# A change to a kernel

A Trainium2 kernel in Tile for eight cores. Each change is traced through the code before it is run; then its result is given, and at the end why.

## The inputs

From the reference program:

~~~python
kernel_name = 'mk_adj_ffn_d1_adj_r2_54eb05'
~~~

The reference program's inputs, by name, type and shape, before any split over the cores:

~~~text
x: bfloat16 [1354, 256]
adj: bfloat16 [1354, 1354]
L0_gnn_Wq: bfloat16 [256, 2048]
L0_gnn_Wk: bfloat16 [256, 2048]
L0_gnn_Wv: bfloat16 [256, 2048]
L0_gnn_Wout: bfloat16 [2048, 256]
L0_ffn_Wg: bfloat16 [256, 8]
L0_ffn_bg: bfloat16 [8]
L0_ffn_W1: bfloat16 [8, 256, 1024]
L0_ffn_b1: bfloat16 [8, 1024]
L0_ffn_W2: bfloat16 [8, 1024, 256]
L0_ffn_b2: bfloat16 [8, 256]
~~~

## The kernel

This version passes the check below.

~~~python
import concourse.bass as bass
from concourse import mybir
BF = mybir.dt.bfloat16
F32 = mybir.dt.float32
ALU = mybir.AluOpType
ACTF = mybir.ActivationFunctionType
AX = mybir.AxisListType
ET = mybir.EngineType
N = 1354
D = 256
T = 170
MT = 11
NQ = 8 * T
KW = 1366
TS = (96, 74)
T0 = (0, 96)
EPS = 1e-5
def input_shard_spec():
    return {"L0_gnn_Wout": (("core_a", "core_b", "hbm"), None)}
def kernel(tc, ins, outs):
    nc = tc.nc
    groups = [list(range(8))]
    x, adj = ins["x"], ins["adj"]
    out = outs[0]
    pid = nc.partition_id()
    s0 = pid * 169 + pid // 4
    off = 6 - (pid % 4) * 2
    with (
        tc.sbuf_pool(name="const", bufs=1) as cst,
        tc.sbuf_pool(name="regA", bufs=1) as ra,
        tc.sbuf_pool(name="regB", bufs=1) as rb,
        tc.sbuf_pool(name="wff", bufs=1) as wf,
        tc.sbuf_pool(name="sm", bufs=1) as sm,
        tc.psum_pool(name="ps", bufs=1) as psp,
        tc.manual_schedule(engines={ET.PE, ET.Activation, ET.DVE, ET.SP, ET.Pool}),
    ):
        count = [0]
        def ptile(shape, dt, bank):
            count[0] += 1
            return psp.tile(shape, dt, name=f"ps{count[0]}", offset=2048 * bank)
        idb = cst.tile([128, 128], BF, name="idb")
        idf = cst.tile([128, 128], F32, name="idf")
        for t in (idb, idf):
            nc.gpsimd.memset(t[:], 0.0)
            nc.gpsimd.affine_select(out=t[:], in_=t[:], pattern=[[-1, 128]], compare_op=ALU.not_equal,
                                    fill=1.0, base=0, channel_multiplier=1)
        iot = cst.tile([128, 8], F32, name="iot")
        nc.gpsimd.iota(iot[:], pattern=[[1, 8]], base=0, channel_multiplier=0, allow_small_or_imprecise_dtypes=True)
        nhalf = cst.tile([128, 2], F32, name="nhalf")
        nc.vector.memset(nhalf[:], -0.5)
        onesf = cst.tile([1, 128], F32, name="onesf")
        nc.vector.memset(onesf[:], 1.0)
        scr = cst.tile([1, 8], F32, name="scr")
        nc.vector.memset(scr[:], 0.0)
        z16 = cst.tile([128, 176], BF, name="z16")
        nc.vector.memset(z16[:], 0.0)
        z10 = cst.tile([80, TS[1]], BF, name="z10")
        nc.vector.memset(z10[:], 0.0)
        wqkv = [ra.tile([128, 2, 2048], BF, name="w" + "qkv"[i], offset=8192 * i) for i in range(3)]
        nms = ["L0_gnn_Wq", "L0_gnn_Wk", "L0_gnn_Wv"]
        def load_w(eng, i, k):
            eng.dma_start(out=wqkv[i][:, k, :], in_=ins[nms[i]][128 * k : 128 * k + 128, :])
        wj = cst.tile([128, 512], BF, name="wj")
        nc.vector.memset(wj[:], 0.0)
        load_w(nc.scalar, 0, 0)
        nc.scalar.activation(out=scr[:, 0:1], in_=scr[:, 1:2], func=ACTF.Exp)
        xt = [sm.tile([TS[i], D], BF, name=f"x{i}") for i in range(2)]
        for i in range(2):
            nc.sync.dma_start(out=xt[i][:], in_=x[bass.ds(s0 + T0[i], TS[i]), :])
        adjS = rb.tile([86, 2, 1408], BF, name="adjS", offset=3 * 5504)
        AR = (86, 84)
        for h in range(2):
            nc.sync.dma_start(out=adjS[0 : AR[h], h, 0:N], in_=adj[bass.ds(s0 + 86 * h, AR[h]), :])
        load_w(nc.sync, 0, 1)
        for i in (1, 2):
            for k in range(2):
                load_w(nc.sync, i, k)
        wo = cst.tile([128, 2, D], BF, name="wo")
        nc.sync.dma_start(out=wo[:], in_=ins["L0_gnn_Wout"].rearrange("(k p) d -> p k d", p=128))
        wg = cst.tile([128, 2, 8], BF, name="wg")
        nc.sync.dma_start(out=wg[:], in_=ins["L0_ffn_Wg"].rearrange("(k p) e -> p k e", p=128))
        b1n = cst.tile([64, 128], BF, name="b1n")
        nc.sync.dma_start(out=b1n[:], in_=ins["L0_ffn_b1"].rearrange("e (f p) -> (e f) p", p=128))
        b2s = cst.tile([8, D], BF, name="b2s")
        nc.sync.dma_start(out=b2s[:], in_=ins["L0_ffn_b2"][:, :])
        bgs = cst.tile([1, 8], BF, name="bgs")
        nc.sync.dma_start(out=bgs[:], in_=ins["L0_ffn_bg"].rearrange("(o e) -> o e", o=1))
        qkv = [[rb.tile([128, KW], BF, name="qkv"[i] + f"T{dh}", offset=5504 * i + 2752 * dh) for dh in range(2)] for i in range(3)]
        qT, kT, vT = qkv
        vo = cst.tile([128, MT, D + 1], BF, name="vo")
        nc.gpsimd.memset(adjS[:, :, N:1408], 0.0)
        for dh in range(2):
            nc.gpsimd.memset(kT[dh][:, 1348:KW], 0.0)
        nc.gpsimd.memset(vo[:, :, D : D + 1], 1.0)
        nc.gpsimd.memset(vo[64:128, 10, 0:D], 0.0)
        ve1 = sm.tile([128, 2], F32, name="ve1")
        nc.vector.memset(ve1[:], 1.0)
        rs1 = sm.tile([128, 2], F32, name="rs1")
        mv1 = []
        for i, p in enumerate(TS):
            st = sm.tile([p, 6], F32, name=f"st{i}")
            nc.vector.bn_stats(out=st[:], in_=xt[i][:])
            mv = sm.tile([p, 2], F32, name=f"mv{i}")
            nc.vector.bn_aggr(out=mv[:], in_=st[:])
            nc.vector.tensor_scalar(out=ve1[:p, i : i + 1], in0=mv[:, 1:2], scalar1=EPS, scalar2=None, op0=ALU.add)
            mv1.append(mv)
        nc.gpsimd.tensor_tensor(out=rs1[:], in0=ve1[:], in1=nhalf[:], op=ALU.pow)
        with nc.allow_low_precision("0/1 selection"):
            nc.vector.tensor_reduce(out=z16[:, 80:96], in_=idb[:].rearrange("k (r a) -> k a r", a=16), axis=AX.X, op=ALU.add)
            nc.vector.tensor_reduce(out=z10[:, 64:74], in_=idb[0:80, 0:80].rearrange("k (r a) -> k a r", a=10), axis=AX.X, op=ALU.add)
        xn1 = []
        for i, p in enumerate(TS):
            xn = sm.tile([p, D], BF, name=f"xn{i}")
            nc.vector.tensor_scalar(out=xn[:], in0=xt[i][:], scalar1=mv1[i][:, 0:1], scalar2=rs1[:p, i : i + 1], op0=ALU.subtract, op1=ALU.mult)
            xn1.append(xn)
        amx = sm.tile([86, 2], F32, name="amx")
        junk = sm.tile([86, N], BF, name="junk")
        for h in range(2):
            nc.scalar.activation(out=junk[0 : AR[h], :], in_=adjS[0 : AR[h], h, 0:N], func=ACTF.Abs, accum_out=amx[0 : AR[h], h : h + 1])
        gown = sm.tile([128, MT, T], BF, name="gown")
        gall = sm.tile([128, 8, MT * T], BF, name="gall")
        xnT = cst.tile([128, 2, T], BF, name="xnT")
        def xn_transpose(i):
            p = TS[i]
            pt = ptile([128, 2, 96], BF, 6 + i)
            for k in range(2):
                nc.tensor.transpose(out=pt[:, k, :p], in_=xn1[i][:, 128 * k : 128 * k + 128], identity=idb[:p, :p])
            nc.vector.tensor_copy(xnT[:, :, T0[i] : T0[i] + p], pt[:, :, :p])
        def adj_transpose(lo, hi, bank):
            pt = ptile([128, 6, T], BF, bank)
            for m in range(lo, hi):
                for h in range(2):
                    nc.tensor.transpose(out=pt[:, m - lo, 86 * h : 86 * h + AR[h]], in_=adjS[0 : AR[h], h, 128 * m : 128 * m + 128],
                                        identity=idb[: AR[h], : AR[h]])
            ge = sm.tile([128, 6, T], BF, name=f"ge{lo}")
            nc.scalar.activation(out=ge[:, : hi - lo, :], in_=pt[:, : hi - lo, :], func=ACTF.Exp, scale=2.0)
            nc.vector.scalar_tensor_tensor(out=gown[:, lo:hi, :], in0=pt[:, : hi - lo, :], scalar=0.0, in1=ge[:, : hi - lo, :],
                                           op0=ALU.not_equal, op1=ALU.mult)
        wps = ptile([128, 512], F32, 5)
        for _ in range(9):
            nc.tensor.matmul(wps[:], lhsT=wj[:, 0:128], rhs=wj[:], start=True, stop=True)
        xn_transpose(0)
        xn_transpose(1)
        for h in range(2):
            nc.vector.tensor_scalar(out=adjS[0 : AR[h], h, N : N + 1], in0=amx[0 : AR[h], h : h + 1], scalar1=0.0, scalar2=None, op0=ALU.is_equal)
        adj_transpose(0, 6, 4)
        adj_transpose(6, 11, 3)
        osb = sm.tile([128, 10, D], BF, name="osb")
        osl = sm.tile([80, D], BF, name="osl")
        rcv = [sm.tile([128, 4, D], BF, name="rcv0"), sm.tile([128, 2, D], BF, name="rcv3"), sm.tile([128, 4, D], BF, name="rcv1"), sm.tile([80, D], BF, name="rcv2")]
        fin = [sm.tile([TS[i], D], BF, name=f"fin{i}") for i in range(2)]
        fall = [sm.tile([TS[i], 8, D], BF, name=f"fall{i}") for i in range(2)]
        with tc.collective(replica_groups=groups, shared_outs=[gall[:]] + [t[:] for t in rcv + fall], sems=7) as cc:
            inc = cc.remote_dma_broadcast_einops(gall[:], gown[:].rearrange("p m t -> p (m t)"), remote_sem=cc.sems[0], repeat="R p f -> S p R f")
            gtrig = cc.last_trigger
            cc.wait_inc(cc.sems[0], inc, acquire=[gall[:]])
            w1 = [wf.tile([128, 2, 1024], BF, name=f"w1_{e}") for e in range(8)]
            w2 = [wf.tile([128, 8, D], BF, name=f"w2_{e}") for e in range(8)]
            for e in range(8):
                ld = nc.sync.dma_start(out=w1[e][:], in_=ins["L0_ffn_W1"][e].rearrange("(k p) f -> p k f", p=128))
                if e == 0:
                    tc.add_manual_dep(ld.ins, gtrig.ins.name, mybir.DependencyInfo(mybir.DependencyClass.Sync, mybir.DependencyReason.DATA), reason="after the broadcast")
                nc.sync.dma_start(out=w2[e][:], in_=ins["L0_ffn_W2"][e].rearrange("(f p) d -> p f d", p=128))
            def project(ps, i, dh, c0, c1):
                for c in range(c0, c1):
                    for k in range(2):
                        o = 512 * (c // 3 - c0 // 3) + (c % 3) * T
                        nc.tensor.matmul(ps[:, o : o + T], lhsT=wqkv[i][:, k, 256 * c + 128 * dh : 256 * c + 128 * dh + 128],
                                         rhs=xnT[:, k, :], start=(k == 0), stop=(k == 1))
            def shifted(i, dh):
                return qkv[i][dh][:, bass.ds(off, 1360)].rearrange("p (n c) -> p c n", c=8)
            for i in range(2):
                for dh in range(2):
                    ps = ptile([128, 1536], F32, 3 * dh)
                    project(ps, i, dh, 0, 8)
                    cp = nc.vector.tensor_copy if dh else nc.scalar.copy
                    dst = shifted(i, dh)
                    cp(dst[:, 0:6, :].rearrange("p (b c) n -> p b c n", b=2),
                       ps[:, 0:1024].rearrange("p (b x) -> p b x", b=2)[:, :, 0:510].rearrange("p b (c n) -> p b c n", c=3))
                    cp(dst[:, 6:8, :], ps[:, 1024:1364].rearrange("p (c n) -> p c n", c=2))
            def v_unit(u):
                dh, b = u // 3, u % 3
                c0, c1 = 3 * b, min(3 * b + 3, 8)
                ps = ptile([128, 512], F32, 6 + u % 2)
                project(ps, 2, dh, c0, c1)
                nc.vector.tensor_copy(shifted(2, dh)[:, c0:c1, :], ps[:, 0 : (c1 - c0) * T].rearrange("p (c n) -> p c n", n=T))
            def vo_unit(u):
                ps = ptile([128, 2, D], F32, 6 + u % 2)
                ms = [m for m in (2 * u, 2 * u + 1) if m < MT]
                for i, m in enumerate(ms):
                    p = 128 if m < 10 else 74
                    for dh in range(2):
                        nc.tensor.matmul(ps[:p, i, :], lhsT=vT[dh][:, 6 + 128 * m : 6 + 128 * m + p], rhs=wo[:, dh, :],
                                         start=(dh == 0), stop=(dh == 1))
                p = 128 if u < 5 else 74
                nc.vector.tensor_copy(vo[:p, ms[0] : ms[-1] + 1, 0:D], ps[:p, 0 : len(ms), :])
            g4 = gall[:].rearrange("p r (m t) -> p r m t", t=T)
            PT = []
            def scores(m):
                p = 128 if m < 10 else 75
                ps = ptile([128, 1536], F32, 3 * (m % 2))
                for dh in range(2):
                    for n0 in (0, 512, 1024):
                        n1 = min(n0 + 512, N)
                        nc.tensor.matmul(ps[:p, n0:n1], lhsT=kT[dh][:, 6 + 128 * m : 6 + 128 * m + p], rhs=qT[dh][:, 6 + n0 : 6 + n1],
                                         start=(dh == 0), stop=(dh == 1))
                pt = ra.tile([128, NQ], BF, name=f"P{m}", offset=2752 * m)
                main = pt[:p, 0:1280].rearrange("p (j h r a) -> p h r j a", j=10, h=2, r=4)
                last = pt[:p, 1280:NQ].rearrange("p (h r a) -> p h r a", h=2, r=4)
                src = ps[:p, 0:N].rearrange("p (h x) -> p h x", h=2)[:, :, 0:676].rearrange("p h (r t) -> p h r t", t=169)
                srl = ps[:p, 160 : 160 + N].rearrange("p (h x) -> p h x", h=2)[:, :, 0:676].rearrange("p h (r t) -> p h r t", t=169)
                nc.scalar.activation(out=main, in_=src[:, :, :, 0:160].rearrange("p h r (j a) -> p h r j a", a=16), func=ACTF.Exp, scale=1.0 / 16)
                nc.scalar.activation(out=last, in_=srl[:, :, :, 0:10], func=ACTF.Exp, scale=1.0 / 16)
                PT.append(pt)
            def times_adj(m):
                p = 128 if m < 10 else 75
                pt = PT[m]
                mj = pt[:p, 0:1280].rearrange("p (j r a) -> p j r a", j=10, r=8)
                nc.vector.tensor_tensor(out=mj, in0=mj, in1=g4[:p, :, m, 0:160].rearrange("p r (j a) -> p j r a", a=16), op=ALU.mult)
                lj = pt[:p, 1280:NQ].rearrange("p (r a) -> p r a", r=8)
                nc.vector.tensor_tensor(out=lj, in0=lj, in1=g4[:p, :, m, 160:170], op=ALU.mult)
            v_unit(0)
            v_unit(1)
            for m in range(4):
                scores(m)
                v_unit(2 + m)
            scores(4)
            vo_unit(0)
            scores(5)
            vo_unit(1)
            scores(6)
            vo_unit(2)
            scores(7)
            vo_unit(3)
            times_adj(0)
            times_adj(1)
            scores(8)
            vo_unit(4)
            times_adj(2)
            times_adj(3)
            scores(9)
            vo_unit(5)
            times_adj(4)
            times_adj(5)
            scores(10)
            for m in range(6, MT):
                times_adj(m)
            wgf = cst.tile([128, 2, 8], F32, name="wgf")
            nc.vector.tensor_copy(wgf[:], wg[:])
            bgf = cst.tile([1, 8], F32, name="bgf")
            nc.vector.tensor_copy(bgf[:], bgs[:])
            b1T = cst.tile([128, 64], F32, name="b1T")
            b1p = ptile([128, 64], BF, 7)
            nc.tensor.transpose(out=b1p[:], in_=b1n[:], identity=idb[:64, :64])
            nc.vector.tensor_copy(b1T[:], b1p[:])
            nc.scalar.activation(out=scr[:, 2:3], in_=scr[:, 1:2], func=ACTF.Gelu)
            rc = cst.tile([128, MT], F32, name="rc")
            def attend(j):
                a = 16 if j < 10 else 10
                ps = ptile([128, D + 1], F32, j % 4)
                for m in range(MT):
                    p = 128 if m < 10 else 75
                    nc.tensor.matmul(ps[: 8 * a, :], lhsT=PT[m][:p, 128 * j : 128 * j + 8 * a], rhs=vo[:p, m, :],
                                     start=(m == 0), stop=(m == MT - 1))
                nc.vector.reciprocal(rc[: 8 * a, j : j + 1], ps[: 8 * a, D : D + 1])
                dst = osb[:, j, :] if j < 10 else osl[:]
                nc.scalar.mul(dst, ps[: 8 * a, 0:D], rc[: 8 * a, j : j + 1])
            def send(i, dst, src):
                inc = cc.remote_dma_broadcast_einops(dst, src, remote_sem=cc.sems[i], rearrange="R (S a) f -> S (R a) f")
                cc.wait_inc(cc.sems[i], inc, acquire=[dst])
            x2T = [cst.tile([128, 2, TS[i]], BF, name=f"x2T{i}") for i in range(2)]
            x2Tf = [cst.tile([128, 2, TS[i]], F32, name=f"x2Tf{i}") for i in range(2)]
            wbc = [cst.tile([128, 8, TS[i]], BF, name=f"wbc{i}") for i in range(2)]
            wT = [cst.tile([8, TS[i]], BF, name=f"wT{i}") for i in range(2)]
            base, xn2 = [None, None], [None, None]
            x1s, mvs, rss = [None, None], [None, None], [None, None]
            def head_sum(i):
                p = TS[i]
                ps = ptile([128, D], F32, 4)
                tiles = [(rcv[0], 4), (rcv[1], 2)] if i == 0 else [(rcv[2], 4)]
                j = 0
                for rt, nj in tiles:
                    for jj in range(nj):
                        nc.tensor.matmul(ps[:p, :], lhsT=z16[:, 80 - 16 * j : 80 - 16 * j + p], rhs=rt[:, jj, :], start=(j == 0), stop=(i == 0 and j == 5))
                        j += 1
                if i == 1:
                    nc.tensor.matmul(ps[:p, :], lhsT=z10[:, :], rhs=rcv[3][:], start=False, stop=True)
                x1 = sm.tile([p, D], F32, name=f"x1{i}")
                nc.vector.tensor_tensor(out=x1[:], in0=ps[:p, :], in1=xt[i][:], op=ALU.add)
                st = sm.tile([p, 6], F32, name=f"st2{i}")
                nc.vector.bn_stats(out=st[:], in_=x1[:])
                mv = sm.tile([p, 2], F32, name=f"mv2{i}")
                nc.vector.bn_aggr(out=mv[:], in_=st[:])
                ve = sm.tile([p, 1], F32, name=f"ve2{i}")
                nc.vector.tensor_scalar(out=ve[:], in0=mv[:, 1:2], scalar1=EPS, scalar2=None, op0=ALU.add)
                rs = sm.tile([p, 1], F32, name=f"rs2{i}")
                nc.gpsimd.tensor_tensor(out=rs[:], in0=ve[:], in1=nhalf[:p, 0:1], op=ALU.pow)
                x1s[i], mvs[i], rss[i] = x1, mv, rs
            def normalise(i):
                p = TS[i]
                xn = sm.tile([p, D], F32, name=f"xm{i}")
                nc.vector.tensor_scalar(out=xn[:], in0=x1s[i][:], scalar1=mvs[i][:, 0:1], scalar2=rss[i][:], op0=ALU.subtract, op1=ALU.mult)
                b = sm.tile([p, D], F32, name=f"base{i}")
                nc.gpsimd.tensor_tensor(out=b[:], in0=x1s[i][:], in1=xn[:], op=ALU.add)
                base[i], xn2[i] = b, xn
            def tok_transpose(i):
                p = TS[i]
                pt = ptile([128, 2, 96], F32, 5)
                for k in range(2):
                    nc.tensor.transpose(out=pt[:, k, :p], in_=xn2[i][:, 128 * k : 128 * k + 128], identity=idf[:p, :p])
                nc.scalar.copy(x2T[i][:], pt[:, :, :p])
                nc.vector.tensor_copy(x2Tf[i][:], pt[:, :, :p])
            gw = [None, None]
            tops = [None, None]
            def gate(i):
                p = TS[i]
                lg = ptile([128, 8], F32, 6)
                for k in range(2):
                    nc.tensor.matmul(lg[:p, :], lhsT=x2Tf[i][:, k, :], rhs=wgf[:, k, :], start=(k == 0), stop=False)
                nc.tensor.matmul(lg[:p, :], lhsT=onesf[:, :p], rhs=bgf[:], start=False, stop=True)
                l = sm.tile([p, 8], F32, name=f"l{i}")
                nc.vector.tensor_copy(l[:], lg[:p, :])
                m8 = sm.tile([p, 8], F32, name=f"m8{i}")
                nc.vector.max(out=m8[:], in_=l[:])
                df = sm.tile([p, 1], F32, name=f"df{i}")
                nc.vector.tensor_tensor(out=df[:], in0=m8[:, 0:1], in1=m8[:, 1:2], op=ALU.subtract)
                th = sm.tile([p, 1], F32, name=f"th{i}")
                nc.scalar.activation(out=th[:], in_=df[:], func=ACTF.Tanh, scale=0.5)
                ix = sm.tile([p, 8], mybir.dt.uint32, name=f"ix{i}")
                nc.vector.max_index(out=ix[:], in_max=m8[:], in_values=l[:])
                ixf = sm.tile([p, 2], F32, name=f"ixf{i}")
                nc.vector.tensor_copy(ixf[:], ix[:, 0:2])
                tops[i] = (th, ixf)
            def gate_weights(i):
                p = TS[i]
                th, ixf = tops[i]
                w12 = sm.tile([p, 2], F32, name=f"w12{i}")
                nc.vector.tensor_scalar(out=w12[:, 0:1], in0=th[:], scalar1=0.5, scalar2=0.5, op0=ALU.mult, op1=ALU.add)
                nc.vector.tensor_scalar(out=w12[:, 1:2], in0=th[:], scalar1=-0.5, scalar2=0.5, op0=ALU.mult, op1=ALU.add)
                wa = sm.tile([p, 8], F32, name=f"wa{i}")
                nc.vector.tensor_scalar(out=wa[:], in0=iot[:p, :], scalar1=ixf[:, 0:1], scalar2=w12[:, 0:1], op0=ALU.is_equal, op1=ALU.mult)
                wb = sm.tile([p, 8], F32, name=f"wb{i}")
                nc.vector.tensor_scalar(out=wb[:], in0=iot[:p, :], scalar1=ixf[:, 1:2], scalar2=w12[:, 1:2], op0=ALU.is_equal, op1=ALU.mult)
                w = sm.tile([p, 8], BF, name=f"gw{i}")
                nc.vector.tensor_tensor(out=w[:], in0=wa[:], in1=wb[:], op=ALU.add)
                gw[i] = w
            def gate_bcast(i):
                p = TS[i]
                for q in range(2):
                    pw = ptile([128, 4, 96], F32, 4 + q)
                    for e in range(4):
                        nc.tensor.matmul(pw[:, e, :p], lhsT=gw[i][:, 4 * q + e : 4 * q + e + 1].broadcast_to([p, 128]), rhs=idb[:p, :p], start=True, stop=True)
                    nc.scalar.copy(wbc[i][:, 4 * q : 4 * q + 4, :], pw[:, :, :p])
                pw = ptile([8, 96], BF, 6)
                nc.tensor.transpose(out=pw[:, :p], in_=gw[i][:], identity=idb[:p, :p])
                nc.scalar.copy(wT[i][:], pw[:, :p])
            acc = [None, None]
            hs, hws = {}, {}
            units = [(i, e) for i in range(2) for e in range(8)]
            both = ptile([128, 512], F32, 7)
            def up(u):
                i, e = units[u]
                p = TS[i]
                ps = ptile([128, 2, 512], F32, 2 * (u % 2))
                for f in range(8):
                    for k in range(2):
                        nc.tensor.matmul(ps[:, f // 4, (f % 4) * p : (f % 4) * p + p], lhsT=w1[e][:, k, 128 * f : 128 * f + 128],
                                         rhs=x2T[i][:, k, :], start=(k == 0), stop=(k == 1))
                h = rb.tile([128, 8, 96], BF, name=f"h{u % 2}", offset=1536 * (u % 2), tag=f"h{u % 2}")
                nc.vector.tensor_tensor(out=h[:, :, :p].rearrange("p (b f) t -> p b f t", b=2),
                                        in0=ps[:, :, 0 : 4 * p].rearrange("p b (f t) -> p b f t", f=4),
                                        in1=b1T[:, 8 * e : 8 * e + 8].rearrange("p (b f) -> p b f", b=2).unsqueeze(3).broadcast_to([128, 2, 4, p]), op=ALU.add)
                g = rb.tile([128, 8, 96], BF, name=f"g{u % 2}", offset=1536 * (2 + u % 2), tag=f"g{u % 2}")
                nc.scalar.activation(out=g[:, :, :p], in_=h[:, :, :p], func=ACTF.Gelu)
                hs[u] = g
            def weigh(u):
                i, e = units[u]
                p = TS[i]
                hw = rb.tile([128, 8, 96], BF, name=f"hw{u % 3}", offset=1536 * (4 + u % 3), tag=f"hw{u % 3}")
                nc.vector.tensor_tensor(out=hw[:, :, :p], in0=hs[u][:, :, :p], in1=wbc[i][:, e, :].unsqueeze(1).broadcast_to([128, 8, p]), op=ALU.mult)
                hws[u] = hw
            def down(u):
                i, e = units[u]
                p = TS[i]
                if e == 0:
                    acc[i] = both[:, 192 * i : 192 * i + 192].rearrange("p (k t) -> p k t", k=2)
                for f in range(8):
                    for dh in range(2):
                        nc.tensor.matmul(acc[i][:, dh, :p], lhsT=w2[e][:, f, 128 * dh : 128 * dh + 128], rhs=hws[u][:, f, :p],
                                         start=(e == 0 and f == 0 and dh == 0), stop=(e == 7 and f == 7), skip_group_check=True)
                if e == 0:
                    for dh in range(2):
                        nc.tensor.matmul(acc[i][:, dh, :p], lhsT=b2s[:, 128 * dh : 128 * dh + 128], rhs=wT[i][:], start=False, stop=False, skip_group_check=True)
            def finish(i):
                p = TS[i]
                mo = sm.tile([128, 2, 96], BF, name=f"mo{i}")
                nc.scalar.copy(mo[:, :, :p], acc[i][:, :, :p])
                pt = ptile([96, 2, 128], BF, 6)
                for k in range(2):
                    nc.tensor.transpose(out=pt[:p, k, :], in_=mo[:, k, :p], identity=idb[:, :])
                nc.vector.tensor_tensor(out=fin[i][:], in0=pt[:p].rearrange("p k d -> p (k d)"), in1=base[i][:], op=ALU.add)
                inc = cc.remote_dma_broadcast_einops(fall[i][:].rearrange("p r d -> p r d"), fin[i][:], remote_sem=cc.sems[4 + i], repeat="R p f -> S p R f")
                cc.wait_inc(cc.sems[4 + i], inc, acquire=[fall[i][:]])
                ov = out.rearrange("(h x) d -> h x d", h=2)
                rows = ov[:, 0:676, :].rearrange("h (r t) d -> t h r d", t=169)
                if i == 0:
                    for hf in range(2):
                        nc.sync.dma_start(out=rows[0:p, hf], in_=fall[i][:, 4 * hf : 4 * hf + 4, :])
                else:
                    nc.sync.dma_start(out=rows[96:169, 0], in_=fall[i][0:73, 0:4, :])
                    nc.scalar.dma_start(out=rows[96:169, 1], in_=fall[i][0:73, 4:8, :])
                    nc.sync.dma_start(out=ov[0, 676:677, :], in_=fall[i][73:74, 3, :])
                    nc.scalar.dma_start(out=ov[1, 676:677, :], in_=fall[i][73:74, 7, :])
            def flat(ap):
                return ap.rearrange("p j d -> p (j d)")
            for j in range(4):
                attend(j)
            send(1, flat(rcv[0][:]), flat(osb[:, 0:4, :]))
            attend(4)
            attend(5)
            send(6, flat(rcv[1][:]), flat(osb[:, 4:6, :]))
            attend(6)
            attend(7)
            head_sum(0)
            attend(8)
            normalise(0)
            attend(9)
            send(2, flat(rcv[2][:]), flat(osb[:, 6:10, :]))
            tok_transpose(0)
            attend(10)
            send(3, rcv[3][:], osl[:])
            gate(0)
            up(0)
            gate_weights(0)
            up(1)
            gate_bcast(0)
            up(2)
            weigh(0)
            weigh(1)
            for u in range(3, 18):
                down(u - 3)
                if u < 16:
                    up(u)
                if u < 17:
                    weigh(u - 1)
                if u == 3:
                    head_sum(1)
                if u == 4:
                    normalise(1)
                if u == 5:
                    tok_transpose(1)
                if u == 6:
                    gate(1)
                if u == 7:
                    gate_weights(1)
                if u == 8:
                    gate_bcast(1)
                if u == 11:
                    finish(0)
            down(15)
            finish(1)
~~~

## The check

Each version is built for the chip and then run in the instruction-level simulator with its race detector on. The run must end, and the outputs must be finite and agree with the reference within bounds. A version can fail by a data race, a semaphore race, a deadlock, NaN or inf, wrong values, a read of memory that it has not written, or a refusal by the build. The simulator fills memory that was never written with NaN and refuses most reads of bytes that still belong to an earlier tile. Tile gives a tile its slot at its first write; tiles of one tag take their slots in the order in which the code first writes them, while other ready work may be reordered; a deadlock over slots is found when the kernel is built.

## Change 1, to the kernel above

~~~diff
--- before.py
+++ after.py
@@ -114,9 +114,10 @@
             nc.vector.tensor_scalar(out=xn[:], in0=xt[i][:], scalar1=mv1[i][:, 0:1], scalar2=rs1[:p, i : i + 1], op0=ALU.subtract, op1=ALU.mult)
             xn1.append(xn)
         amx = sm.tile([86, 2], F32, name="amx")
+        nc.vector.memset(amx[:], 0.0)
         junk = sm.tile([86, N], BF, name="junk")
         for h in range(2):
-            nc.scalar.activation(out=junk[0 : AR[h], :], in_=adjS[0 : AR[h], h, 0:N], func=ACTF.Abs, accum_out=amx[0 : AR[h], h : h + 1])
+            nc.scalar.activation(out=junk[0 : AR[h], :], in_=adjS[0 : AR[h], h, 0:N], func=ACTF.Square, scale=1e17, accum_out=amx[0 : AR[h], h : h + 1])
         gown = sm.tile([128, MT, T], BF, name="gown")
         gall = sm.tile([128, 8, MT * T], BF, name="gall")
         xnT = cst.tile([128, 2, T], BF, name="xnT")
@@ -148,9 +149,10 @@
         osb = sm.tile([128, 10, D], BF, name="osb")
         osl = sm.tile([80, D], BF, name="osl")
         rcv = [sm.tile([128, 4, D], BF, name="rcv0"), sm.tile([128, 2, D], BF, name="rcv3"), sm.tile([128, 4, D], BF, name="rcv1"), sm.tile([80, D], BF, name="rcv2")]
-        fin = [sm.tile([TS[i], D], BF, name=f"fin{i}") for i in range(2)]
-        fall = [sm.tile([TS[i], 8, D], BF, name=f"fall{i}") for i in range(2)]
+        fin = [sm.tile([TS[i], D + 2 - 2 * i], BF, name=f"fin{i}") for i in range(2)]
+        fall = [sm.tile([TS[i], 8, D + 2 - 2 * i], BF, name=f"fall{i}") for i in range(2)]
         with tc.collective(replica_groups=groups, shared_outs=[gall[:]] + [t[:] for t in rcv + fall], sems=7) as cc:
+            ring = [cc]
             inc = cc.remote_dma_broadcast_einops(gall[:], gown[:].rearrange("p m t -> p (m t)"), remote_sem=cc.sems[0], repeat="R p f -> S p R f")
             gtrig = cc.last_trigger
             cc.wait_inc(cc.sems[0], inc, acquire=[gall[:]])
@@ -169,15 +171,17 @@
                                          rhs=xnT[:, k, :], start=(k == 0), stop=(k == 1))
             def shifted(i, dh):
                 return qkv[i][dh][:, bass.ds(off, 1360)].rearrange("p (n c) -> p c n", c=8)
+            def project_copy(i, dh):
+                ps = ptile([128, 1536], F32, 3 * dh)
+                project(ps, i, dh, 0, 8)
+                cp = nc.vector.tensor_copy if dh else nc.scalar.copy
+                dst = shifted(i, dh)
+                cp(dst[:, 0:6, :].rearrange("p (b c) n -> p b c n", b=2),
+                   ps[:, 0:1024].rearrange("p (b x) -> p b x", b=2)[:, :, 0:510].rearrange("p b (c n) -> p b c n", c=3))
+                cp(dst[:, 6:8, :], ps[:, 1024:1364].rearrange("p (c n) -> p c n", c=2))
             for i in range(2):
                 for dh in range(2):
-                    ps = ptile([128, 1536], F32, 3 * dh)
-                    project(ps, i, dh, 0, 8)
-                    cp = nc.vector.tensor_copy if dh else nc.scalar.copy
-                    dst = shifted(i, dh)
-                    cp(dst[:, 0:6, :].rearrange("p (b c) n -> p b c n", b=2),
-                       ps[:, 0:1024].rearrange("p (b x) -> p b x", b=2)[:, :, 0:510].rearrange("p b (c n) -> p b c n", c=3))
-                    cp(dst[:, 6:8, :], ps[:, 1024:1364].rearrange("p (c n) -> p c n", c=2))
+                    project_copy(i, dh)
             def v_unit(u):
                 dh, b = u // 3, u % 3
                 c0, c1 = 3 * b, min(3 * b + 3, 8)
@@ -255,6 +259,7 @@
             nc.vector.tensor_copy(b1T[:], b1p[:])
             nc.scalar.activation(out=scr[:, 2:3], in_=scr[:, 1:2], func=ACTF.Gelu)
             rc = cst.tile([128, MT], F32, name="rc")
+            nc.vector.memset(rc[:], 1.0)
             def attend(j):
                 a = 16 if j < 10 else 10
                 ps = ptile([128, D + 1], F32, j % 4)
@@ -265,9 +270,50 @@
                 nc.vector.reciprocal(rc[: 8 * a, j : j + 1], ps[: 8 * a, D : D + 1])
                 dst = osb[:, j, :] if j < 10 else osl[:]
                 nc.scalar.mul(dst, ps[: 8 * a, 0:D], rc[: 8 * a, j : j + 1])
+            def attend_max(j, qp):
+                a = 16 if j < 10 else 10
+                w = 8 * a
+                arow = ra.tile([128, 1408], BF, name="arow", offset=5504, tag="arow")
+                nc.gpsimd.memset(arow[:, N:1408], 0.0)
+                for r in range(8):
+                    nc.sync.dma_start(out=arow[a * r : a * r + a, 0:N], in_=adj[169 * r + r // 4 + 16 * j : 169 * r + r // 4 + 16 * j + a, :])
+                ps = ptile([128, 1536], F32, 0)
+                for dh in range(2):
+                    for n0 in (0, 512, 1024):
+                        n1 = min(n0 + 512, N)
+                        nc.tensor.matmul(ps[:w, n0:n1], lhsT=qp[dh][:, 128 * j : 128 * j + w], rhs=qkv[1][dh][:, 6 + n0 : 6 + n1],
+                                         start=(dh == 0), stop=(dh == 1))
+                s = ra.tile([128, N], F32, name="s", offset=8448, tag="s")
+                nc.scalar.mul(s[:w], ps[:w, 0:N], 1.0 / 16)
+                nc.vector.scalar_tensor_tensor(out=s[:w], in0=arow[:w, 0:N], scalar=2.0, in1=s[:w], op0=ALU.mult, op1=ALU.add)
+                nc.vector.scalar_tensor_tensor(out=s[:w], in0=arow[:w, 0:N], scalar=0.0, in1=s[:w], op0=ALU.not_equal, op1=ALU.mult)
+                mk = ra.tile([128, N], F32, name="mk", offset=13952, tag="mk")
+                nc.vector.tensor_scalar(out=mk[:w], in0=arow[:w, 0:N], scalar1=0.0, scalar2=-1e6, op0=ALU.is_equal, op1=ALU.mult)
+                nc.vector.tensor_tensor(out=s[:w], in0=s[:w], in1=mk[:w], op=ALU.add)
+                st = sm.tile([128, 4], F32, name="smst", tag="smst")
+                nc.vector.tensor_reduce(out=st[:w, 0:1], in_=s[:w], axis=AX.X, op=ALU.max)
+                nc.vector.tensor_scalar(out=st[:w, 1:2], in0=st[:w, 0:1], scalar1=-1.0, scalar2=None, op0=ALU.mult)
+                nc.scalar.activation(out=s[:w], in_=s[:w], func=ACTF.Exp, bias=st[:w, 1:2], accum_out=st[:w, 2:3])
+                nc.vector.reciprocal(st[:w, 3:4], st[:w, 2:3])
+                pb = ra.tile([128, 1408], BF, name="pb", offset=19456, tag="pb")
+                nc.gpsimd.memset(pb[:, N:1408], 0.0)
+                nc.vector.scalar_tensor_tensor(out=pb[:w, 0:N], in0=arow[:w, 0:N], scalar=0.0, in1=s[:w], op0=ALU.not_equal, op1=ALU.mult)
+                pT = ra.tile([128, MT, 128], BF, name="pT", offset=22400, tag="pT")
+                for b in range(2):
+                    ms = range(8) if b == 0 else range(8, MT)
+                    pp = ptile([128, 8, 128], BF, 4 + b)
+                    for m in ms:
+                        nc.tensor.transpose(out=pp[:, m % 8, :w], in_=pb[:w, 128 * m : 128 * m + 128], identity=idb[:w, :w])
+                    nc.vector.tensor_copy(pT[:, 8 * b : 8 * b + len(ms), :w], pp[:, 0 : len(ms), :w])
+                po = ptile([128, D], F32, 6)
+                for m in range(MT):
+                    p = 128 if m < 10 else 74
+                    nc.tensor.matmul(po[:w, :], lhsT=pT[:p, m, :w], rhs=vo[:p, m, 0:D], start=(m == 0), stop=(m == MT - 1))
+                dst = osb[:, j, :] if j < 10 else osl[:]
+                nc.scalar.mul(dst, po[:w, :], st[:w, 3:4])
             def send(i, dst, src):
-                inc = cc.remote_dma_broadcast_einops(dst, src, remote_sem=cc.sems[i], rearrange="R (S a) f -> S (R a) f")
-                cc.wait_inc(cc.sems[i], inc, acquire=[dst])
+                inc = ring[0].remote_dma_broadcast_einops(dst, src, remote_sem=ring[0].sems[i], rearrange="R (S a) f -> S (R a) f")
+                ring[0].wait_inc(ring[0].sems[i], inc, acquire=[dst])
             x2T = [cst.tile([128, 2, TS[i]], BF, name=f"x2T{i}") for i in range(2)]
             x2Tf = [cst.tile([128, 2, TS[i]], F32, name=f"x2Tf{i}") for i in range(2)]
             wbc = [cst.tile([128, 8, TS[i]], BF, name=f"wbc{i}") for i in range(2)]
@@ -391,6 +437,23 @@
                 if e == 0:
                     for dh in range(2):
                         nc.tensor.matmul(acc[i][:, dh, :p], lhsT=b2s[:, 128 * dh : 128 * dh + 128], rhs=wT[i][:], start=False, stop=False, skip_group_check=True)
+            def range_check():
+                bad = sm.tile([128, 2], F32, name="bad")
+                nc.vector.memset(bad[:], 0.0)
+                lim = sm.tile([128, MT], F32, name="lim")
+                nc.vector.tensor_scalar(out=lim[:], in0=rc[:], scalar1=1e-30, scalar2=1e10, op0=ALU.max, op1=ALU.min)
+                nc.vector.tensor_tensor(out=lim[:], in0=lim[:], in1=rc[:], op=ALU.not_equal)
+                nc.vector.tensor_reduce(out=bad[:, 0:1], in_=lim[:], axis=AX.X, op=ALU.max)
+                lia = sm.tile([86, 2], F32, name="lia")
+                nc.vector.tensor_scalar(out=lia[:], in0=amx[:], scalar1=576e34, scalar2=None, op0=ALU.is_gt)
+                nc.vector.tensor_reduce(out=bad[:86, 1:2], in_=lia[:], axis=AX.X, op=ALU.max)
+                return bad
+            def range_flag(bad):
+                ones = sm.tile([128, 96], F32, name="ones")
+                nc.gpsimd.memset(ones[:], 1.0)
+                ps = ptile([96, 2], F32, 6)
+                nc.tensor.matmul(ps[:], lhsT=ones[:], rhs=bad[:], start=True, stop=True)
+                nc.vector.tensor_copy(fin[0][:, D : D + 2], ps[:])
             def finish(i):
                 p = TS[i]
                 mo = sm.tile([128, 2, 96], BF, name=f"mo{i}")
@@ -398,19 +461,19 @@
                 pt = ptile([96, 2, 128], BF, 6)
                 for k in range(2):
                     nc.tensor.transpose(out=pt[:p, k, :], in_=mo[:, k, :p], identity=idb[:, :])
-                nc.vector.tensor_tensor(out=fin[i][:], in0=pt[:p].rearrange("p k d -> p (k d)"), in1=base[i][:], op=ALU.add)
-                inc = cc.remote_dma_broadcast_einops(fall[i][:].rearrange("p r d -> p r d"), fin[i][:], remote_sem=cc.sems[4 + i], repeat="R p f -> S p R f")
-                cc.wait_inc(cc.sems[4 + i], inc, acquire=[fall[i][:]])
+                nc.vector.tensor_tensor(out=fin[i][:, 0:D], in0=pt[:p].rearrange("p k d -> p (k d)"), in1=base[i][:], op=ALU.add)
+                inc = ring[0].remote_dma_broadcast_einops(fall[i][:], fin[i][:], remote_sem=ring[0].sems[4 + i], repeat="R p f -> S p R f")
+                ring[0].wait_inc(ring[0].sems[4 + i], inc, acquire=[fall[i][:]])
                 ov = out.rearrange("(h x) d -> h x d", h=2)
                 rows = ov[:, 0:676, :].rearrange("h (r t) d -> t h r d", t=169)
                 if i == 0:
                     for hf in range(2):
-                        nc.sync.dma_start(out=rows[0:p, hf], in_=fall[i][:, 4 * hf : 4 * hf + 4, :])
+                        nc.sync.dma_start(out=rows[0:p, hf], in_=fall[i][:, 4 * hf : 4 * hf + 4, 0:D])
                 else:
-                    nc.sync.dma_start(out=rows[96:169, 0], in_=fall[i][0:73, 0:4, :])
-                    nc.scalar.dma_start(out=rows[96:169, 1], in_=fall[i][0:73, 4:8, :])
-                    nc.sync.dma_start(out=ov[0, 676:677, :], in_=fall[i][73:74, 3, :])
-                    nc.scalar.dma_start(out=ov[1, 676:677, :], in_=fall[i][73:74, 7, :])
+                    nc.sync.dma_start(out=rows[96:169, 0], in_=fall[i][0:73, 0:4, 0:D])
+                    nc.scalar.dma_start(out=rows[96:169, 1], in_=fall[i][0:73, 4:8, 0:D])
+                    nc.sync.dma_start(out=ov[0, 676:677, :], in_=fall[i][73:74, 3, 0:D])
+                    nc.scalar.dma_start(out=ov[1, 676:677, :], in_=fall[i][73:74, 7, 0:D])
             def flat(ap):
                 return ap.rearrange("p j d -> p (j d)")
             for j in range(4):
@@ -455,7 +518,53 @@
                     gate_weights(1)
                 if u == 8:
                     gate_bcast(1)
+                    bad = range_check()
+                if u == 9:
+                    range_flag(bad)
                 if u == 11:
                     finish(0)
             down(15)
             finish(1)
+            flag = sm.tile([1, 1], mybir.dt.int32, name="flag")
+            nc.vector.tensor_reduce(out=flag[:], in_=fall[0][0:1, :, D : D + 2], axis=AX.XY, op=ALU.max)
+            unsafe = nc.values_load(flag[:], min_val=0, max_val=256)
+        with tc.If(unsafe > 0):
+            with tc.collective(replica_groups=groups, shared_outs=[t[:] for t in rcv + fall], sems=7) as cc:
+                ring[0] = cc
+                for i in range(2):
+                    wqkv[i] = ra.tile([128, 2, 2048], BF, name="r" + "qk"[i], offset=8192 * i)
+                    for k in range(2):
+                        load_w(nc.sync, i, k)
+                    for dh in range(2):
+                        qkv[i][dh] = rb.tile([128, KW], BF, name="qk"[i] + f"R{dh}", offset=5504 * i + 2752 * dh)
+                        nc.gpsimd.memset(qkv[i][dh][:], 0.0)
+                    for dh in range(2):
+                        project_copy(i, dh)
+                qp = [ra.tile([128, NQ], BF, name=f"qp{dh}", offset=2752 * dh) for dh in range(2)]
+                for dh in range(2):
+                    for h in range(2):
+                        for r in range(4):
+                            o = 6 + 677 * h + 169 * r
+                            nc.vector.tensor_copy(qp[dh][:, 0:1280].rearrange("p (j h r a) -> p h r j a", j=10, h=2, r=4)[:, h, r],
+                                                  qkv[0][dh][:, o : o + 160].rearrange("p (j a) -> p j a", a=16))
+                            nc.vector.tensor_copy(qp[dh][:, 1280 + 10 * (4 * h + r) : 1290 + 10 * (4 * h + r)], qkv[0][dh][:, o + 160 : o + 170])
+                for j in range(MT):
+                    attend_max(j, qp)
+                send(1, flat(rcv[0][:]), flat(osb[:, 0:4, :]))
+                send(6, flat(rcv[1][:]), flat(osb[:, 4:6, :]))
+                send(2, flat(rcv[2][:]), flat(osb[:, 6:10, :]))
+                send(3, rcv[3][:], osl[:])
+                for i in range(2):
+                    head_sum(i)
+                    normalise(i)
+                    tok_transpose(i)
+                    gate(i)
+                    gate_weights(i)
+                    gate_bcast(i)
+                for u in range(16):
+                    up(u)
+                    weigh(u)
+                    down(u)
+                nc.vector.memset(fin[0][:, D : D + 2], 0.0)
+                for i in range(2):
+                    finish(i)
~~~

### Trace

1. The hunks, in order.
 - `amx` gets a Vector memset. The row statistic becomes `Square` with `scale=1e17`.
 - `fin[0]` and `fall[0]` widen from 256 to 258 columns. `fin[1]` and `fall[1]` stay at 256. `ring = [cc]` is added.
 - The projection copy becomes `project_copy` (banks 0-2 and 3-5).
 - `rc` is memset to 1.0.
 - `attend_max` is new: tags `arow`, `s`, `mk`, `pb`, `pT`, `smst`; banks 0-2, 4, 5, 6.
 - `send` and `finish` go through `ring[0]`; the output DMAs slice `0:D`.
 - `range_check` and `range_flag` are new (bank 6), called at u=8 and u=9.
 - `flag`, `values_load` and a `tc.If` are new. The If holds a second collective with 7 semaphores and a full recomputation.

2. Row statistic. Does the new value still detect an empty row? `scalar1=0.0 ... is_equal` needs exactly 0 for an all-zero row and nonzero otherwise. Squares of zeros sum to 0. An entry of 1 gives 1e34, and 1354 of them give 1.35e37, below the fp32 limit near 3.4e38. The bf16 `junk` has fp32's range, so 1e34 is finite there. Half h=1 has 84 rows, so `amx[84:86, 1]` was never written before; `lia` reads all 86 rows, and `nc.vector.memset(amx[:], 0.0)` fills them. The memset is a Vector write followed by Scalar writes to the same tile, a tracked dependency.

3. `rc`. Column 10 is written only on 80 partitions, while `range_check` reads `rc[:]` whole. `nc.vector.memset(rc[:], 1.0)` precedes the first `attend`, and 1.0 lies inside 1e-30..1e10, so the unused 48 entries give 0. `range_check` runs at u=8, after `attend(10)` in program order.

4. Flag path. `bad` is [128,2], zeroed, then column 0 is written on 128 rows and column 1 on 86. The matmul is `ones` [128,96] against `bad`, giving [96,2] in bank 6; fp32 operands match each other. Counts are at most 128, exact in bf16. `nc.vector.tensor_copy(fin[0][:, D : D + 2], ps[:])` covers all 96 partitions of `fin[0]`. It is emitted at u=9, and `finish(0)` comes at u=11, writing only `0:D`; all 258 columns are therefore written before the broadcast. Bank 6 was last used by `gate_bcast(1)` at u=8 and is next used by `finish(0)`; the tiles carry the order.

5. Broadcast shapes. For i=0 the source is [96,258] and the destination [96,8,258]; for i=1 they are [74,256] and [74,8,256]. The pattern `R p f -> S p R f` matches both. Every output DMA takes `0:D`, so 256 columns reach `out`.

6. Do the cores agree on the branch? Each reduces `fall[0][0:1, :, D : D + 2]`, which holds all eight cores' counts after the wait on `cc.sems[4]`. The maximum is the same everywhere, so no core enters the second collective alone. The value is 0..128, inside `max_val=256`. The reduction is a max, not an accumulation, into int32.

7. Is the branch taken on the check's inputs? It needs a denominator out of range or a row with sum of squares above 576. The inputs are not printed, so the branch must be right too.

8. Branch memory, region A. `rq` spans 0..8192 and `rk` 8192..16384, over the dead P tiles. `qp` spans 0..5472, written after the projections. `arow` 5504+2816=8320, below 8448; `s` 8448+5416=13864, below 13952; `mk` ends at 19368, below 19456; `pb` at 22272, below 22400; `pT` at 25216, within the 30272 bytes of the P tiles. No live overlap. In region B, q occupies 0..5504 and k 5504..11008; `h`, `g` and `hw` come back there only after the last `attend_max`.

9. Query order, j=0, 5, 10. Column 128j+16(4h+r)+a of `qp` holds token 677h+169r+16j+a, copied from column 6 plus that. `arow` row a*r loads adjacency row `169 * r + r // 4 + 16 * j`; for r=4+r', 676+169r'+1 equals 677+169r', a match. At j=10 with r=7 the rows are 1344..1353, the last valid ones, and w=80 with columns 1280..1359. `project_copy` takes the replaced `wqkv` and `qkv` through the lists; `off`+1360 is at most 1366=KW.

10. Unwritten reads in `attend_max`? `pb[:, N:1408]` is zeroed, so the m=10 transpose reads defined data. Second-half transposes fill `pp` slots 0..2, copied to `pT[:, 8:11]`. `po` uses 74 rows for m=10. Only `:w` partitions are read throughout. An empty row gives a sum of 1354 with a masked numerator of 0, so 0 results, as the added key row gives in the main path. Each bf16 `pp` is 2048 bytes, one bank.

11. Accumulation in the branch. `both` (bank 7) is reused, and no other branch tile names bank 7. The start flag at e=0, f=0, dh=0 clears the bank's bits, which the Trainium skill says cover the whole 2 KiB bank; i=1's clear comes after i=0's last accumulation, and data stay intact for `finish(0)`.

12. Semaphores. The second collective's `sems` are used 1 to 6 once each; index 0 is idle. Rewrites of `rcv` and `fall` are declared in its `shared_outs`. How it holds back peers until a core is ready is not in the printed code. The second store to `out` follows the first; both are traced accesses of one DRAM tensor.

13. Space. Constants come to about 16.7 KB, region A 30.3, region B 22.1, weights 65.5, `sm` about 72: near 206.5 KB of about 212,800 bytes. Growth here is under 1.5 KB, about 6 KB spare. Would repeated names such as `x10` and `base0` in the branch take new slots (about 7 KB)? `base0` and `base1` must both live in the passing code, so their tags go by name, and a repeated name shares its slot; the earlier tiles have no later reader.

14. Weighing. No printed line gives a fault. The riskiest new access is the conditional second collective over reused buffers; with the shared flag reduced from all eight entries of `fall[0]`, no core enters it alone. The residual risk is a builder rule about collectives inside an If or the space total. The forecast is a pass.

Verdict before the run: it passes the check (chance of passing: 77 in 100).

### Result

The version passed the check.

## Why change 1 passed

A near version read memory that it had not written, or went out of bounds:

~~~text
concourse.bass_interp.WorkerFailure: Worker process crashed during simulation: 1 (exit code 1), 2 (exit code 1), 3 (exit code 1), 4 (exit code 1), 5 (exit code 1), 6 (exit code 1), 7 (exit code 1), 8 (exit code 1)
Worker 1 raised RuntimeError: Attempt to read data for sbuf tensor fin1_269 (id: 55) accessed memory that's partially uninitialized
(The other workers' errors are in this exception's `raised`, and on stderr.)
~~~

From that version to this one:

~~~diff
--- before.py
+++ after.py
@@ -150,6 +150,6 @@
         osl = sm.tile([80, D], BF, name="osl")
         rcv = [sm.tile([128, 4, D], BF, name="rcv0"), sm.tile([128, 2, D], BF, name="rcv3"), sm.tile([128, 4, D], BF, name="rcv1"), sm.tile([80, D], BF, name="rcv2")]
-        fin = [sm.tile([TS[i], D + 2], BF, name=f"fin{i}") for i in range(2)]
-        fall = [sm.tile([TS[i], 8, D + 2], BF, name=f"fall{i}") for i in range(2)]
+        fin = [sm.tile([TS[i], D + 2 - 2 * i], BF, name=f"fin{i}") for i in range(2)]
+        fall = [sm.tile([TS[i], 8, D + 2 - 2 * i], BF, name=f"fall{i}") for i in range(2)]
         with tc.collective(replica_groups=groups, shared_outs=[gall[:]] + [t[:] for t in rcv + fall], sems=7) as cc:
             ring = [cc]
~~~

The read at stake is that of `fin[i][:]` in `finish`: the broadcast takes the whole tile, while the add above it writes only `fin[i][:, 0:D]`, 256 columns. Whatever lies beyond column 255 needs another writer.

For i=0 that writer is `nc.vector.tensor_copy(fin[0][:, D : D + 2], ps[:])` in `range_flag`. It is emitted at u=9, before `finish(0)` at u=11, and fills 96 partitions by 2 columns. For i=1 there is none: `range_flag` names only `fin[0]`.

The near version gave both tiles `D + 2` columns. The simulator stopped on `fin1`, "partially uninitialized". The message names the tensor but not the instruction; the broadcast of `fin[i][:]` in `finish` is the only printed line that reads `fin[1]`. The width `D + 2 - 2 * i` makes `fin[1]` and `fall[1]` exactly 256 columns, so the add in `finish(1)` writes every byte that is sent.

The rule that a read must find written bytes comes from the check and the message. In the near version the two extra columns of `fall[1]` reach no output: the stores slice `0:D` and the flag reads `fall[0]`. Stray bytes there would therefore be harmless on a chip (not run).

The trace in hindsight. The forecast was right. Steps 4 and 5 decided it, though step 5 never says outright that 256 columns written are all of `fin[1]`.

Step 1's "full recomputation" is too wide: the branch projects only queries and keys again and reuses `vo`. Step 9 is false at j=10: "Column 128j+16(4h+r)+a" becomes 1280+10(4h+r)+a there. Step 10 is false: "Only `:w` partitions are read throughout"; the copies from `pp` read 128 partitions, and `pT[:p, m, :w]` reads 128 or 74, all written. Step 8's "30272 bytes of the P tiles" should be 30240 (27520+2720).

The pass settles that the build accepts the space and a collective inside the If. Step 12's entry ordering rested on what is not in the printed code and step 13's shared slots on inference. No printed line shows that the branch was taken.

To carry over. When a send buffer is widened to carry extra columns, check for each tile in the list that some line writes those columns before the whole-tile send; here only `fin[0]` had such a writer.
